# A change to a kernel

A Trainium2 kernel in raw Bass. Each change is traced through the code before it is run; then its result is given, and at the end why.

## The inputs

The reference program's inputs, by name, type and shape:

~~~text
L0_attn_x: float32 [2, 1024, 128]
L0_attn_w_qkv: float32 [128, 384]
L0_attn_w_out: float32 [128, 128]
L0_attn_head_scales: float32 [8]
L0_ffn_norm1_w: float32 [128]
L0_ffn_norm2_w: float32 [128]
L0_ffn_Wq: float32 [128, 128]
L0_ffn_Wdkv: float32 [64, 128]
L0_ffn_Wuk: float32 [128, 64]
L0_ffn_Wuv: float32 [128, 64]
L0_ffn_Wo: float32 [128, 128]
L0_ffn_ln_g: float32 [64]
L0_ffn_ln_b: float32 [64]
L0_ffn_gate_w: float32 [4, 128]
L0_ffn_gate_b: float32 [4]
L0_ffn_W1: float32 [4, 512, 128]
L0_ffn_b1: float32 [4, 512]
L0_ffn_W2: float32 [4, 128, 512]
L0_ffn_b2: float32 [4, 128]
~~~

## The kernel

This version passes the check below. Parts that the changes do not touch are left out, as marked.

~~~python
from contextlib import ExitStack
import numpy as np
import concourse.bass as bass
from concourse import mybir
F32 = mybir.dt.float32
BF16 = mybir.dt.bfloat16
I32 = mybir.dt.int32
ALU = mybir.AluOpType
ACT = mybir.ActivationFunctionType
AX_X = mybir.AxisListType.X
P = 128
B, T, C = 2, 1024, 128
NT = B * T // P
TB = T // P
NB = B * T // 512
HG = 4
VW = 32
E, HID = 4, 512
HC = HID // P
LAT = 64
SLOTS = 3
VSLOTS = 2
PSLOTS = 4
PARTS = 3
NEG = -1.0e30
class Attention:
    def __init__(self, n, hd, products, scale):
        self.n, self.hd, self.products, self.scale = n, hd, products, scale
        self.heads = C // hd
        self.gb = self.heads // HG
        self.groups = B * self.gb
        self.gw = HG * hd
        self.kprod = len(products) * hd
ATT = [Attention(0, 16, [(0, 0), (0, 1), (1, 0), (1, 1), (0, 2), (2, 0)], 16 ** -0.5),
       Attention(1, 8, [(0, 0), (0, 1), (1, 0), (1, 1), (0, 2), (2, 0), (1, 2), (2, 1)], 8 ** -0.5)]
KMAX = 96
KEXP = KMAX + 3
GROUPS = [(at, g) for at in ATT for g in range(at.groups)]
NF = len(GROUPS)
def exp_steps():
    out = []
    for qb in range(T // 512):
        for j in [*range(4 * qb, 4 * qb + 4), *range(4 * qb)]:
            lo = max(0, (j - 4 * qb) * P)
            out.append((qb, j, lo, 512 - lo, j >= 4 * qb))
    return out
STEPS = exp_steps()
NS = len(STEPS)
END = [max(s for s in range(NS) if STEPS[s][0] == qb) for qb in range(T // 512)]
def exp_units():
    out = []
    for s, (_, _, _, n, _) in enumerate(STEPS):
        nh = min(HG, 512 // n)
        out += [(s, h, nh) for h in range(0, HG, nh)]
    return out
UNITS = exp_units()
NU = len(UNITS)
LAST_UNIT = [max(v for v in range(NU) if UNITS[v][0] == s) for s in range(NS)]
MASKED = [s for s in range(NS) if STEPS[s][4]]
NM = len(MASKED)
def max_units():
    out = []
    for i in range(TB):
        for c in range(i // 4 + 1):
            w = min(512, (i + 1) * P - 512 * c)
            nh = min(HG, 512 // w)
            out += [(i, c, h, nh, w) for h in range(0, HG, nh)]
    return out
MAXES = max_units()
NX = len(MAXES)
assert NX % 2 == 0 and NS % PSLOTS == 0
LAG = 2
SCB, SCN = 0, 2
SIDE = [2, 3]
PVB = 4
MAXB, MAXN = 5, 3
def split_block(M):
    return M // 8, M // 4 % 2, M // 2 % 2, M % 2
def backbone():
    out = []
    for u in range(NX):
        out.append((-1 + u / (NX + 6), ("max", 0, u)))
    out += [(-0.1, ("combine", 0)), (-0.09, ("turnmax", 0)), (-0.08, ("rows", 0))]
    taken = [NX] + [0] * NF
    later = []
    total = HG * sum(st[3] for st in STEPS)
    for F in range(NF + 1):
        passed = 0
        def add(step, w=0):
            nonlocal passed
            pos = F + passed / total
            out.append((pos, step))
            passed += w
            for e in later:
                e[0] -= 1
            while later and later[0][0] <= 0:
                out.append((pos, later.pop(0)[1]))
            for G in range(F + 1, min(F + 3, NF)):
                lo, hi = MAX_LATE if G == ATT[0].groups else (max(MAX_SPREAD[0], 1 - G), MAX_SPREAD[1])
                while taken[G - 1] == NX and taken[G] < min(NX, int(NX * (F + passed / total - (G - 1) - lo) / (hi - lo))):
                    out.append((pos, ("max", G, taken[G])))
                    taken[G] += 1
                    if taken[G] == NX:
                        out.append((pos, ("combine", G)))
                        for wait, what in ((2, "turnmax"), (2, "rows")):
                            later.append([wait, (what, G)])
                        later.sort(key=lambda e: e[0])
        def product(s):
            if s >= LAG or F:
                G, r = (F, s - LAG) if s >= LAG else (F - 1, s - LAG + NS)
                add(("pv", G, r))
                if r in END:
                    q = END.index(r)
                    for wait, what in ((1, "evac"), (3, "turn")):
                        later.append([wait, (what, G, q)])
                    later.sort(key=lambda e: e[0])
        for s in range(NS if F < NF else LAG):
            units = [v for v in range(NU) if UNITS[v][0] == s] if F < NF else []
            for v in units:
                add(("scores", F, v), UNITS[v][2] * STEPS[s][3])
                if v == units[min(1, len(units) - 1)]:
                    product(s)
            if not units:
                product(s)
            elif STEPS[s][4]:
                out.append((out[-1][0], ("mask", F, s)))
    out += [(NF + 0.5, e[1]) for e in later]
    return out
MAX_SPREAD = (-0.13, 0.84)
MAX_LATE = (0.48, 0.88)
def before_first(b):
    out = [("feed", "x", b, 0), ("feat", "x", b, 0), ("feed", "x", b, 1), ("feat", "x", b, 1)]
    M0 = 4 * b
    for m in range(M0, M0 + 5):
        if m < M0 + 4:
            out.append(("proj", m, 0))
        if m > M0:
            out.append(("mid", m - 1))
        if m < M0 + 4:
            out.append(("hi", m))
        if m > M0:
            out += [("lo", m - 1), ("store", m - 1)]
            if m - 1 == 1:
                out.append(("load", 0, 0))
        if m < M0 + 4:
            out.append(("r1", m))
    for i in range(2):
        out += [("v_proj", 0, b, i), ("v_out", 0, b, i)]
    return out
def root(of, b, blocks):
    return [("root", of, b, blocks, part) for part in range(4)]
def rms(n, b, blocks):
    out = [("square", n, b, i) for i in blocks] + [("square_sum", n, b, i) for i in blocks]
    out += root(f"rms{n}", b, blocks) + [("hat", n, b, i) for i in blocks]
    for i in blocks:
        if n:
            out.append(("x12", b, i))
        out += [("feed", f"hat{n}", b, i), ("feat", f"hat{n}", b, i)]
    return out
def output(n, b, blocks):
    out = []
    for i in blocks:
        out += [("feed", f"att{n}", b, i), ("feat", f"att{n}", b, i)]
    for i in blocks:
        out += [("y", n, b, i), ("residual", n, b, i)]
    return out
def both(kind, *args):
    return [(kind, *args, i) for i in range(2)]
def between(b):
    out = output(0, b, (0, 1))
    out += both("moments", 0, b) + root("x1", b, (0, 1)) + both("layer_norm", 0, b)
    out += rms(0, b, (0, 1))
    M0 = 8 + 4 * b
    tail = {}
    def block(m):
        rest = tail.pop(m - 1, [])
        own = [("proj", m, 0), ("rotate", m, 0), ("proj", m, 1), ("rotate", m, 1), ("rotated", m)]
        tail[m] = [("hi", m), ("r1", m), ("mid", m), ("lo", m), ("store", m)]
        mixed = []
        for k in range(5):
            mixed.append(own[k])
            mixed += rest[k:k + 1]
        return mixed + ([("load", ATT[0].groups, 0)] if m == 10 else [])
    out += [("latent", b, 0), ("lat_copy", b, 0), ("latent", b, 1), ("lat_copy", b, 1)]
    q0 = block(M0)
    roots = root("latent", b, (0, 1))
    out += q0[:1] + [("lat_moments", b, 0)] + q0[1:3] + [("lat_moments", b, 1)] + q0[3:4] + roots[:2] + q0[4:] + roots[2:]
    q1 = block(M0 + 1)
    out += q1[:3] + both("lat_norm", b) + q1[3:]
    for i in range(2):
        out += [("lat_turn", b, i), ("lat_feat", b, i)]
    out += block(M0 + 2) + block(M0 + 3)
    v = []
    for i in range(2):
        v += [("v_proj", 1, b, i), ("v_out", 1, b, i)]
    last = tail.pop(M0 + 3)
    for k in range(5):
        out += [last[k]] + v[k:k + 1]
    return out
def ready(b, blocks):
    out = output(1, b, blocks) + rms(1, b, blocks)
    for i in blocks:
        out += [("gate", b, i), ("pick", b, i)]
    return out
def experts(b, i):
    out = []
    for c in range(E * HC + 2):
        if c < E * HC:
            out += [("hidden", b, i, c), ("relu", b, i, c)]
        if c % HC == 1 and c > HC:
            e = c // HC - 1
            out += [("expert", b, i, e, t) for t in range(4)] + [("pick_up", b, i, e)]
    return out + [("moments", 2, b, i)] + root("result", b, (i,)) + [("layer_norm", 2, b, i), ("out", b, i)]
READER = {"feed": "feat", "y": "residual", "latent": "lat_copy", "lat_turn": "lat_feat", "v_proj": "v_out",
          "gate": "pick", "hidden": "relu", "expert": "pick_up"}
LONG = {"layer_norm": 1.5, "hat": 2.0, "lat_norm": 2.0, "moments": 1.5, "pick": 1.5}
def spread(steps, first, last):
    total, passed, out = sum(LONG.get(s[0], 1.0) for s in steps), 0, []
    for s in steps:
        out.append((first + (last - first) * passed / total, s))
        passed += LONG.get(s[0], 1.0)
    return out
def loads(position, F):
    return [(position, ("load", F, k)) for k in range(2)]
def schedule():
    out = backbone()
    out += spread(before_first(0), -3, -2) + loads(-2, 0)[1:]
    out += spread(before_first(1), -1.5, -0.5) + [(-1.0, ("copy_v", 0)), *loads(-0.45, 1)]
    out += loads(0.02, 2) + loads(1.02, 3)
    out += [(0.05, ("weights",)), (0.7, ("partners",)), (0.6, ("b2_parts",))]
    out += [(-1.005 + 0.7 * F, ("pads", F)) for F in range(SLOTS)]
    out += spread(between(0), *BETWEEN[0]) + loads(BETWEEN[0][1], 4)[1:] + loads(BETWEEN[0][1], 5)
    out += spread(between(1), *BETWEEN[1])
    for F in range(6, NF):
        out += loads(F - 2 + 0.02, F)
    out += [(F - 1 + 0.4, ("copy_v", F)) for F in range(1, NF)]
    out += [(F - 2 + 0.1, ("zeros", F)) for F in range(ATT[0].groups, ATT[0].groups + SLOTS)]
    out += spread(ready(0, (0, 1)) + experts(0, 0) + experts(0, 1), *AFTER)
    out += spread(ready(1, (0,)), *LAST) + [(12.9, ("quiet",))]
    out += spread(experts(1, 0), 13, 14) + spread(ready(1, (1,)), 13, 13.7) + spread(experts(1, 1), 14, 15)
    return [s for _, s in sorted(out, key=lambda e: e[0])]
BETWEEN = [(2.21, 3.2), (4.21, 5.95)]
AFTER = (8.21, 11.8)
LAST = (11.81, 12.4)
SCHEDULE = schedule()
def plan():
    nth, bank_of, freed_by, turn_of = {}, {}, {}, {}
    seen, reader = {}, {}
    banks, nth_use = list(range(8)), {}
    for s in SCHEDULE:
        kind = s[0]
        seen[kind] = seen.get(kind, 0) + 1
        assert s not in nth
        nth[s] = seen[kind]
        if s == ("load", 0, 1):
            banks = [0, 1] + SIDE
        elif s == ("load", 2, 0):
            banks = SIDE
        elif kind == "quiet":
            banks = list(range(8))
        if kind == "expert" and s[4]:
            bank_of[s] = bank_of[s[:4] + (0,)]
        elif kind in READER or kind == "proj":
            bank = min((b for b in banks if b not in reader or reader[b] in nth), key=lambda b: nth_use.get(b, -1))
            nth_use[bank] = len(nth)
            bank_of[s] = bank
            if bank in reader:
                freed_by[s] = reader[bank]
            if kind == "proj":
                reader[bank] = ("r1", s[1]) if s[1] < 8 else ("rotate", s[1], s[2])
            else:
                reader[bank] = (READER[kind],) + s[1:4]
        if kind == "feed" and s[1][:3] == "att":
            assert ("turn", ATT[0].groups * int(s[1][3]) + ATT[int(s[1][3])].gb * (s[2] + 1) - 1, s[3]) in nth, s
        if kind in ("max", "turn", "turnmax"):
            turn_of[s] = len(turn_of) + 1
    return nth, bank_of, freed_by, turn_of
NTH, BANK_OF, FREED_BY, TURN_OF = plan()
STEP_KINDS = sorted({s[0] for s in SCHEDULE})
def nth(*step):
    return NTH[step]
def build(nc, a, out):
    ctx = ExitStack()
    with ctx:
        def sb(name, shape, dt=F32):
            return ctx.enter_context(nc.sbuf_tensor(name, shape, dt))
        def sem(name):
            return ctx.enter_context(nc.semaphore(name))
        ps = ctx.enter_context(nc.psum_tensor("ps", [P, 8, 512], F32))
        ident = sb("ident", [P, P])
        identb = sb("identb", [P, P], BF16)
        cmask = sb("cmask", [P, HG, P], BF16)
        w_qkv = sb("w_qkv", [P, 3 * C])
        w_out = sb("w_out", [P, C])
        hs = sb("hs", [P, 8])
        sign = sb("sign", [P, 8, 3])
        geo = sb("geo", [P, 8, 3])
        geot = sb("geot", [P, 8])
        geou = sb("geou", [P, 8])
        wk = sb("wk", [P, C])
        norm_w = sb("norm_w", [P, 2])
        wq2 = sb("wq2", [P, 2, C])
        wdkv = sb("wdkv", [P, LAT])
        wuk = sb("wuk", [LAT, 2, C])
        wuv = sb("wuv", [LAT, C])
        wo = sb("wo", [P, C])
        ln_gb = sb("ln_gb", [LAT, 2])
        gate_w = sb("gate_w", [P, E])
        gate_b = sb("gate_b", [P, E])
        cos = sb("cos", [P, T])
        sin = sb("sin", [P, T])
        w1 = sb("w1", [P, E * HID])
        b1 = sb("b1", [P, E * HC])
        w2 = sb("w2", [P, E * HC, C])
        b2p = sb("b2p", [3, E * C], BF16)
        ones3 = sb("ones3", [3, P], BF16)
        x0 = sb("x0", [P, NT, C])
        x1 = sb("x1", [P, NT, C])
        xn = sb("xn", [P, NT, C])
        feat = sb("feat", [P, B * T])
        att = sb("att", [P, TB, B * C])
        stats = sb("stats", [P, NT, 6])
        mv = sb("mv", [P, NT, 2])
        rstd = sb("rstd", [P, 5, NT])
        parts = sb("parts", [P, PARTS, 3, 512], BF16)
        vall = sb("vall", [P, B * T])
        work = sb("work", [P, 2 * HC * 512])
        hid = work[:, :].rearrange("p (s c n) -> p s c n", s=2, c=HC)
        rest = work[:, 0:1024].rearrange("p (s n) -> p s n", s=2)
        rope = work[:, 1024:2560].rearrange("p (s n) -> p s n", s=3)
        lat = work[:, 2560:3072].rearrange("p (t l) -> p t l", l=LAT)
        latT = work[0:LAT, 3072:4096]
        b2, b2r = rope[0:1, 0, :], rope[0:1, 1, :]
        b2s = parts[0:1, 2, :, :]
        qs = sb("qs", [P, SLOTS, HG, T], BF16)
        ks = sb("ks", [P, SLOTS, HG, T], BF16)
        vs = sb("vs", [P, VSLOTS, TB, HG * VW])
        pr = sb("pr", [P, PSLOTS, HG, 512])
        ot = sb("ot", [P, 2, 512])
        rc = sb("rc", [P, 2, 4, HG])
        mparts = sb("mparts", [P, SLOTS, HG, TB, 2])
        nmax = sb("nmax", [P, SLOTS, HG * TB])
        nrow = sb("nrow", [HG * TB, 2, P])
        nparts = sb("nparts", [HG * TB, SLOTS, 3, P], BF16)
        logit = sb("logit", [P, NT, E])
        lmax = sb("lmax", [P, NT])
        eq = sb("eq", [P, NT, E])
        onehot = sb("onehot", [P, NT, E])
        used = sb("used", [P, 2, NT])
        scr = [[nc.dram_tensor(f"scr{n}{k}", [3, B, C, T], BF16, kind="Internal").ap() for k in "qk"]
               for n in range(2)]
        done = {k: sem("done_" + k) for k in STEP_KINDS if k not in (
            "scores", "max", "store", "load", "rows", "out", "quiet", "weights", "turn", "turnmax",
            "b2_parts", "combine")}
        x_in = [sem(f"x_in{n}") for n in range(NB)]
        wqkv_in, geo_in, w_in, cs_in, moe_in, b2_in = (
            sem(n) for n in ("wqkv_in", "geo_in", "w_in", "cs_in", "moe_in", "b2_in"))
        made = sem("made")
        dchain, gchain = sem("dchain"), sem("gchain")
        wk_made, b2_split, b2_moved = sem("wk_made"), sem("b2_split"), sem("b2_moved")
        scored, exped = sem("scored"), sem("exped")
        given, taken = sem("given"), sem("taken")
        combined = sem("combined")
        ns_hi, ns_mid, np_ready = sem("ns_hi"), sem("ns_mid"), sem("np_ready")
        rc_done = sem("rc_done")
        stored = [sem(f"stored{i}") for i in range(PARTS)]
        qk_in = [sem(f"qk_in{i}") for i in range(SLOTS)]
        rows_in, out_done = sem("rows_in"), sem("out_done")
        block = ctx.enter_context(nc.Block())
        def loaded(F):
            return sum(32 * len(GROUPS[G][0].products) for G in range(F % SLOTS, F + 1, SLOTS))
        def stored_value(M):
            return 16 * (M // PARTS + 1)
        def scores_at(F, v):
            s, _, nh = UNITS[v]
            bank = ps[:, SCB + (F * NU + v) % SCN, 0:nh * STEPS[s][3]]
            return bank.rearrange("p (h n) -> p h n", h=nh)
        def turn_bank(*step):
            return ps[:, MAXB + TURN_OF[step] % MAXN, :]
        def maxes_at(F, u):
            _, _, _, nh, w = MAXES[u]
            return turn_bank("max", F, u)[:, 0:nh * w].rearrange("p (h w) -> p h w", h=nh)
        def by_group(at, b):
            return vall[:, b * T:(b + 1) * T].rearrange("p (g i w) -> p g i w", g=at.gb, i=TB)
        def side(*step):
            return ps[:, BANK_OF[step], :]
        def tiles(t, b, i):
            return t[:, block_tiles(b, i), :]
        def block_tiles(b, i):
            return slice(TB * b + 4 * i, TB * b + 4 * i + 4)
        def columns(b, i):
            return slice(b * T + i * 512, b * T + i * 512 + 512)
        @block.sync
        def _(sp):
            x_view = a["x"].rearrange("b (t p) c -> p (b t) c", p=P)
            for n in range(NB):
                sp.dma_start(x0[:, 4 * n:4 * n + 4, :], x_view[:, 4 * n:4 * n + 4, :]).then_inc(x_in[n], 16)
                if n == 0:
                    sp.dma_start(w_qkv[:, :], a["w_qkv"]).then_inc(wqkv_in, 16)
                    sp.dma_start(hs[:, :], a["hs"]).then_inc(geo_in, 16)
                    sp.dma_start(sign[:, :, :], a["sign"].rearrange("p (h j) -> p h j", j=3)).then_inc(geo_in, 16)
            def weights():
                for dst, src in [(w_out[:, :], "w_out"), (wq2[:, 0, :], "WqT"), (wdkv[:, :], "WdkvT"),
                                 (wuk[:, 0, :], "WukT"), (wuv[:, :], "WuvT"), (wo[:, :], "WoT"),
                                 (norm_w[:, 0:1], "norm1"), (norm_w[:, 1:2], "norm2"),
                                 (ln_gb[:, 0:1], "ln_g"), (ln_gb[:, 1:2], "ln_b"),
                                 (gate_w[:, :], "gateT"), (gate_b[:, :], "gate_b")]:
                    sp.dma_start(dst, a[src]).then_inc(w_in, 16)
                sp.dma_start(b2, a["b2"]).then_inc(b2_in, 16)
                sp.dma_start(cos[:, :], a["cos"]).then_inc(cs_in, 16)
                sp.dma_start(sin[:, :], a["sin"]).then_inc(cs_in, 16)
                for dst, src in [(w1[:, :], "W1T"), (w2[:, :, :], "W2T"), (b1[:, :], "b1T")]:
                    sp.dma_start(dst, a[src]).then_inc(moe_in, 16)
            def move_b2():
                sp.wait_ge(b2_split, 3)
                for p in range(3):
                    sp.dma_start(b2p[p:p + 1, :], b2s[:, p, :]).then_inc(b2_moved, 16)
            def store(M):
                n, b, k, i = split_block(M)
                sp.wait_ge(done["lo"], nth("lo", M))
                dst = scr[n][k][:, b, :, i * 512:(i + 1) * 512]
                sp.dma_start(dst.rearrange("a c t -> c a t"), parts[:, M % PARTS, :, :]).then_inc(stored[M % PARTS], 16)
            def load(F, k):
                at, g = GROUPS[F]
                first = 8 * at.n + 4 * (g // at.gb) + 2 * k
                for M in range(first, first + 2):
                    sp.wait_ge(stored[M % PARTS], stored_value(M))
                if F >= SLOTS:
                    sp.wait_ge(scored, (F - SLOTS + 1) * NU)
                for j, pair in enumerate(at.products):
                    src = scr[at.n][k][pair[k]].rearrange("b c t -> (b c) t")[g * at.gw:(g + 1) * at.gw, :]
                    sp.dma_start((qs, ks)[k][j * at.hd:(j + 1) * at.hd, F % SLOTS, :, :],
                                 src.rearrange("(h d) t -> d h t", d=at.hd)).then_inc(qk_in[F % SLOTS], 16)
            def rows(F):
                sp.wait_ge(np_ready, F + 1)
                for p in range(3):
                    sp.dma_start(qs[KMAX + p:KMAX + p + 1, F % SLOTS, :, :].rearrange("a h t -> a (h t)"),
                                 nparts[:, F % SLOTS, p, :]).then_inc(rows_in, 16)
            o_view = out.rearrange("b (t p) c -> p (b t) c", p=P)
            for kind, *args in SCHEDULE:
                if kind == "store":
                    store(*args)
# ... lines 443 to 456 left out
        def _(pool):
# ... lines 458 to 475 left out
            def pads(slot):
                pool.wait_ge(*before)
                pool.memset(ks[KMAX:KEXP, slot, :, :], 1.0).then_inc(done["pads"], 1)
                pool.wait_ge(done["pads"], nth("pads", slot))
            def zeros(F):
                pool.wait_ge(scored, (F - SLOTS + 1) * NU)
                pool.wait_ge(*before)
                pool.memset(qs[ATT[1].kprod:KMAX, F % SLOTS, :, :], 0.0).then_inc(done["zeros"], 1)
                pool.wait_ge(done["zeros"], nth("zeros", F))
            def copy_v(F):
                at, g = GROUPS[F]
                b = g // at.gb
                pool.wait_ge(done["v_out"], nth("v_out", at.n, b, 1))
                if F >= VSLOTS:
                    pool.wait_ge(done["pv"], nth("pv", F - VSLOTS, NS - 1))
                dst = vs[:, F % VSLOTS, :, :].rearrange("p t (h v) -> p t h v", v=VW)[:, :, :, 1:1 + at.hd]
                src = by_group(at, b)[:, g % at.gb, :, :].rearrange("p i (h d) -> p i h d", h=HG)
                pool.tensor_copy(dst, src).then_inc(done["copy_v"], 1)
            def mask(F, s):
                p = pr[:, s % PSLOTS, :, 0:P]
                pool.wait_ge(exped, nth("scores", F, LAST_UNIT[s]))
                pool.affine_select(out=p, in_=p, compare_op=ALU.is_ge, fill=0.0, base=0,
                                   pattern=[[0, HG], [1, P]], channel_multiplier=-1).then_inc(done["mask"], 1)
            for step in SCHEDULE:
# ... lines 500 to 508 left out
                elif kind == "rotated":
                    M, = args
# ... lines 511 to 514 left out
                elif kind == "r1" and args[0] >= 8:
                    M, = args
# ... lines 517 to 520 left out
                elif kind == "lo" and args[0] >= 4:
                    M, = args
# ... lines 523 to 543 left out
        def _(pe):
            def wait_bank(*step):
                if step in FREED_BY:
                    reader = FREED_BY[step]
                    pe.wait_ge(done[reader[0]], nth(*reader))
# ... lines 549 to 602 left out
            def turn(F, q):
                pe.wait_ge(done["evac"], nth("evac", F, q))
                pe.wait_ge(taken, TURN_OF["turn", F, q] - MAXN)
                bank = turn_bank("turn", F, q)
                for t in range(4):
                    last = pe.transpose(bank[:, t * P:(t + 1) * P], ot[:, q, t * P:(t + 1) * P], ident[:, :])
                last.then_inc(given, 1)
            def turn_max(F):
                pe.wait_ge(combined, F + 1)
                pe.wait_ge(taken, TURN_OF["turnmax", F] - MAXN)
                pe.transpose(turn_bank("turnmax", F)[0:HG * TB, 0:P], nmax[:, F % SLOTS, :], ident[:, :]).then_inc(given, 1)
            def feed(src, b, i):
# ... lines 615 to 617 left out
                elif src[:3] == "att":
                    at = ATT[int(src[3])]
                    F = GROUPS.index((at, at.gb * (b + 1) - 1))
# ... lines 621 to 646 left out
            def by_tiles(step, src, weight, width=C):
                wait_bank(*step)
                for t in range(4):
                    last = pe.matmul(side(*step)[:, t * width:(t + 1) * width], src[:, t * P:(t + 1) * P], weight,
                                     start=True, stop=True)
                last.then_inc(done[step[0]], 1)
            def expert(b, i, e, t):
                to = side("expert", b, i, e, t)[:, t * P:(t + 1) * P]
                wait_bank("expert", b, i, e, t)
                pe.wait_ge(done["relu"], nth("relu", b, i, e * HC + HC - 1))
                pe.matmul(to, ones3[0:3, :], b2p[0:3, e * C:(e + 1) * C], start=True, stop=False, skip_group_check=True)
                for c in range(HC):
                    last = pe.matmul(to, hid[:, e % 2, c, t * P:(t + 1) * P], w2[:, e * HC + c, :],
                                     start=False, stop=(c == HC - 1), skip_group_check=True)
                last.then_inc(done["expert"], 1)
# ... lines 662 to 722 left out
        def _(act):
            for step in SCHEDULE:
# ... lines 725 to 746 left out
                elif kind == "hi":
                    M, = args
# ... lines 749 to 757 left out
                elif kind == "mid":
                    M, = args
                    act.wait_ge(done["r1"], nth("r1", M))
                    act.copy(parts[:, M % PARTS, 1, :], rest[:, M % 2, :]).then_inc(done["mid"], 1)
                elif kind == "v_out":
# ... lines 763 to 765 left out
                    if n == 1:
                        F = ATT[0].gb * (b + 1) - 1
# ... lines 768 to 799 left out
        def _(dve):
            linked = [0]
            def link(ins):
                linked[0] += 1
                ins.then_inc(dchain, 1)
                dve.wait_ge(dchain, linked[0])
            def combine(F):
                dve.wait_ge(taken, TURN_OF["max", F, NX - 1])
                dve.tensor_reduce(nmax[:, F % SLOTS, :], mparts[:, F % SLOTS, :, :, :].rearrange("p h i c -> p (h i) c"),
                                  AX_X, ALU.max, negate=True).then_inc(combined, 1)
            def split_max(F):
                index = TURN_OF["turnmax", F]
                src, np = turn_bank("turnmax", F)[0:HG * TB, 0:P], nparts[:, F % SLOTS, :, :]
                dve.wait_ge(given, index)
                dve.tensor_copy(np[:, 0, :], src).then_inc(ns_hi, 1)
                dve.wait_ge(ns_hi, F + 1)
                dve.tensor_tensor(nrow[:, 0, :], src, np[:, 0, :], ALU.subtract).then_inc(taken, 1)
                dve.wait_ge(taken, index)
                dve.tensor_copy(np[:, 1, :], nrow[:, 0, :]).then_inc(ns_mid, 1)
                dve.wait_ge(ns_mid, F + 1)
                dve.tensor_tensor(np[:, 2, :], nrow[:, 0, :], np[:, 1, :], ALU.subtract).then_inc(np_ready, 1)
            def normalise(F, q):
                at, g = GROUPS[F]
                src = turn_bank("turn", F, q).rearrange("p (t h v) -> p t h v", t=4, h=HG)
                dve.wait_ge(given, TURN_OF["turn", F, q])
                dve.reciprocal(rc[:, q, :, :], src[:, :, :, 0]).then_inc(rc_done, 1)
                dve.wait_ge(rc_done, 2 * F + q + 1)
                dst = att[:, 4 * q:4 * q + 4, g * at.gw:(g + 1) * at.gw].rearrange("p i (h d) -> p i h d", h=HG)
                w = rc[:, q, :, :].unsqueeze(3).broadcast_to([P, 4, HG, at.hd])
                dve.tensor_tensor(dst, src[:, :, :, 1:1 + at.hd], w, ALU.mult).then_inc(taken, 1)
            def moments(src, tiles):
                for t in tiles:
                    last = dve.bn_stats(stats[:, t, :], src(t))
                link(last)
                for t in tiles:
                    last = dve.bn_aggr(mv[:, t, :], stats[:, t, :])
                return last
# ... lines 837 to 857 left out
            def b2_parts():
                dve.wait_ge(b2_in, 16)
                dve.wait_ge(stored[2], stored_value(5))
                dve.tensor_copy(b2s[:, 0, :], b2).then_inc(b2_split, 1)
                dve.wait_ge(b2_split, 1)
                link(dve.tensor_tensor(b2r, b2, b2s[:, 0, :], ALU.subtract))
                dve.tensor_copy(b2s[:, 1, :], b2r).then_inc(b2_split, 1)
                dve.wait_ge(b2_split, 2)
                dve.tensor_tensor(b2s[:, 2, :], b2r, b2s[:, 1, :], ALU.subtract).then_inc(b2_split, 1)
            def partners():
                dve.wait_ge(w_in, 16 * 12)
                half = ATT[1].hd // 2
                for w in (wq2, wuk):
                    own = w[:, 0, :].rearrange("p (h d) -> p h d", d=2 * half)
                    pair = w[:, 1, :].rearrange("p (h d) -> p h d", d=2 * half)
                    link(dve.tensor_scalar(pair[:, :, 0:half], own[:, :, half:2 * half], -1.0, None, ALU.mult))
                    link(dve.tensor_copy(pair[:, :, half:2 * half], own[:, :, 0:half]))
                dve.engine_nop().then_inc(done["partners"], 1)
# ... lines 876 to 900 left out
            for step in SCHEDULE:
# ... lines 902 to 920 left out
                elif kind == "r1" and args[0] < 8:
                    M, = args
# ... lines 923 to 927 left out
                elif kind == "lo" and args[0] < 4:
                    M, = args
# ... lines 930 to 1001 left out
OUT = ((B, T, C), "float32")
def shape_constants():
    half = ATT[1].hd // 2
    inv = (np.float32(1.0) / np.power(np.float32(10000.0), np.arange(half, dtype=np.float32) / np.float32(half))).astype(np.float32)
    angle = (np.arange(T, dtype=np.float32)[None, :] * inv[:, None]).astype(np.float32)
    angle = np.tile(angle, (C // half, 1))
    signs = np.array([[(i >> 2 & 1) * 2 - 1, (i >> 1 & 1) * 2 - 1, (i & 1) * 2 - 1] for i in range(8)], np.float32)
    return {"cos": np.cos(angle), "sin": np.sin(angle), "sign": np.tile(signs.reshape(1, 24), (P, 1))}
def kernel(L0_attn_x, L0_attn_w_qkv, L0_attn_w_out, L0_attn_head_scales, L0_ffn_norm1_w, L0_ffn_norm2_w,
# ... lines 1011 to 1028 left out
    for name, value in given.items():
        v = np.ascontiguousarray(value)
        arrays[f"in_{name}"] = v
        aps[name] = nc.dram_tensor(f"in_{name}", v.shape, mybir.dt.from_np(v.dtype), kind="ExternalInput").ap()
    out = nc.dram_tensor("out_0", OUT[0], F32, kind="ExternalOutput").ap()
# ... lines 1034 to 1037 left out
~~~

## The check

Each version is built for the chip and then run in the instruction-level simulator with its race detector on. The run must end, and the outputs must be finite and agree with the reference within bounds. A version can fail by a data race, a semaphore race, a deadlock, NaN or inf, wrong values, a read of memory that it has not written, or a refusal by the build. The simulator fills memory that was never written with NaN and refuses most reads of bytes that still belong to an earlier tile.

## Change 1, to the kernel above

~~~diff
--- before.py
+++ after.py
@@ -126,8 +126,8 @@
                 out.append((out[-1][0], ("mask", F, s)))
     out += [(NF + 0.5, e[1]) for e in later]
     return out
-MAX_SPREAD = (-0.13, 0.84)
-MAX_LATE = (0.48, 0.88)
+MAX_SPREAD = (-0.2, 0.78)
+MAX_LATE = (0.48, 0.95)
 def before_first(b):
     out = [("feed", "x", b, 0), ("feat", "x", b, 0), ("feed", "x", b, 1), ("feat", "x", b, 1)]
     M0 = 4 * b
~~~

### Trace

1. The diff has one hunk, two constants.
 - `MAX_SPREAD` (-0.13, 0.84) becomes (-0.2, 0.78). It sets when the `max` steps of most groups are emitted in `backbone()`. Touched: turn banks 5..7, `given`, `taken`, `mparts` and, through those groups' `combine`, `turnmax` and `rows`, also `combined`, `np_ready`, `rows_in` and rows KMAX.. of `qs`.
 - `MAX_LATE` (0.48, 0.88) becomes (0.48, 0.95). It does the same for group `ATT[0].groups`, and so moves its `combine`, `turnmax` and `rows`. Touched: `combined`, `np_ready`, `rows_in`, and rows KMAX.. of `qs`.

2. Sizes. ATT[0] has 128/16 = 8 heads, gb = 2, groups = 4. ATT[1] has 16 heads, gb = 4, groups = 8. NF = 12. The n values of STEPS are 512, 384, 256, 128, then 512, 384, 256, 128, then 512 four times, so NS = 12. The sum is 4608 and `total` is 18432. MAXES per i: 1+2+4+4+5+6+8+8 = 38 = NX, which is even as asserted.

3. MAX_SPREAD, first trips. Does `max` for G = 1 or 2 come before its load? G = 1 has lo = max(-0.2, 0) = 0, and its loads are at -0.45. G = 2 may start in F = 0 once passed/total exceeds 0.8 (and `taken[1] == NX`, reached at 0.78); `loads(0.02, 2)` is earlier. This closes.

4. MAX_SPREAD, middle and end. G = F+2 starts near F+0.8. For G = 8 that is 6.8, with loads at 6.02 and `between(1)` ended at 5.95. For G = 11 it is 9.8, loads at 9.02. The load waits `scored` for group G-3, which ends at G-2. The last `max` 11 finishes at 10.78, before `quiet` at 12.9. No order is inverted here.

5. Slot reuse. Could `split_max(F)` overwrite `nparts[:, F % SLOTS]` while `rows(F-3)` still reads it? `turnmax` F follows all scores of group F-3 on PE by position, and DVE waits `given`. Those scores consume the rows, though their waits are in left-out lines of `scores`. The distance stays above one whole group except as examined next.

6. Turn banks. `TURN_OF` is numbered from SCHEDULE itself, `turn` and `turn_max` wait `taken` at index minus MAXN, and DVE increments in the same order. Reordering renumbers consistently.

7. MAX_LATE: loads. `max` 4 starts at 3.48 and `load` 4,1 is at 3.2, so the start is safe.

8. MAX_LATE: end. Does group 4's maximum work finish in time for group 4's scores? In F = 3 the last step (s = 11, n = 512) has four units of weight 512, each 0.0278. Before it passed/total is 16384/18432 = 0.8889. The adds are: unit 0 → 0.9167, unit 1 → 0.9444, `pv` (weight 0), unit 2 → 0.9722, unit 3 → 1.0.
 - At 0.9444: int(38 × 0.4644/0.47) = int(37.55) = 37, so one `max` is missing. The `pv` add gives 37 again.
 - At 0.9722: the value exceeds 38, so `max` 37 is taken and `combine` 4 is emitted. `later.append([wait, (what, G)])` is run with wait 2 for `turnmax` and `rows`.
 - Add of unit 3: `e[0] -= 1` gives 1, and nothing is popped.
 - F = 4, s = 0, first add: `out.append((pos, step))` puts in `("scores", 4, 0)` first, then the wait falls to 0, and `turnmax` 4 and `rows` 4 are popped behind it.

9. Does the final sort repair this? All three have position 4 + 0/18432 = 4.0, and `sorted(..., key=lambda e: e[0])` is stable. The order remains scores(4,0), turnmax(4), rows(4). Under the old 0.88, completion came at 0.8889, with five adds left in F = 3, so both were popped before unit 1 of the last step had passed.

10. Consequence. PE runs SCHEDULE in order, so it meets `scores` 4,0 before `turn_max(4)`. `rows(4)` fills `qs[KMAX:KEXP]` of slot 1, the negated maxima that the product with the ones in `ks` adds. It waits `sp.wait_ge(np_ready, F + 1)`, i.e. 5. That comes only from `split_max(4)`, which waits `given` from `turn_max(4)`, which sits behind the scores on PE. The body of `scores` is left out. `rows_in` exists to announce these rows, and if the scores wait for group 4's 48 increments, PE, DVE and sync form a cycle. Without such a wait, the reads by the units after `scores` 4,0, queued on PE behind `turn_max(4)`, would instead race the DMA.

11. Group 5. In F = 3, after 0.9722, int(38 × 0.1722/0.98) = 6 `max` steps follow in a burst. Loads 5 are at 3.2, so this is harmless.

12. Ranking. The spread change looks sound. The late change moves a producer behind its consumer on the same PE queue, on every schedule. A hang at the first scores of group 4 is forecast; a data race is the alternative only if the unseen lines lack the wait.

Verdict before the run: it deadlocks (chance of passing: 3 in 100).

### Result

The version deadlocked.

~~~text
DeadlockException: Deadlock detected!
simulate(): machine quiescent with 22 timeline(s) still parked — deadlock:
  core 0 I-2204: parked on SemWait { wait: SyncWait { sync_type: semaphore, id: 170, ant_name: Some("rows_in"), wait_mode: sem_ge_imm, wait_value: Some(240), wait_reg: None }, receive_overhead_ns: 12 }
  core 0 I-232: parked on SemWait { wait: SyncWait { sync_type: semaphore, id: 162, ant_name: Some("np_ready"), wait_mode: sem_ge_imm, wait_value: Some(5), wait_reg: None }, receive_overhead_ns: 0 }
  core 0 I-5543: parked on SemWait { wait: SyncWait { sync_type: semaphore, id: 155, ant_name: Some("scored"), wait_mode: sem_ge_imm, wait_value: Some(153), wait_reg: None }, receive_overhead_ns: 8 }
  core 0 I-573: parked on SemWait { wait: SyncWait { sync_type: semaphore, id: 156, ant_name: Some("exped"), wait_mode: sem_ge_imm, wait_value: Some(156), wait_reg: None }, receive_overhead_ns: 35 }
  core 0 I-7194: parked on SemWait { wait: SyncWait { sync_type: semaphore, id: 157, ant_name: Some("given"), wait_mode: sem_ge_imm, wait_value: Some(209), wait_reg: None }, receive_overhead_ns: 7 }
[cut]
~~~

## Trying a fix

Steps 8 to 10 found it. `rows_in` 240 is 48 times five groups; `scored` 153 is group 4's first unit, `np_ready` 5 is `rows(4)`, and `given` 209 is group 4's `turnmax`. The printed message is cut. `MAX_LATE` must complete group 4 by 0.9444.

~~~diff
--- before.py
+++ after.py
@@ -128,5 +128,5 @@
     return out
 MAX_SPREAD = (-0.2, 0.78)
-MAX_LATE = (0.48, 0.95)
+MAX_LATE = (0.48, 0.94)
 def before_first(b):
     out = [("feed", "x", b, 0), ("feat", "x", b, 0), ("feed", "x", b, 1), ("feat", "x", b, 1)]
~~~

At 17408/18432, 38 × 0.4644/0.46 exceeds 38, so `combine` 4 is emitted after unit 1. The `pv` and unit 2 adds use up the wait of 2, and `turnmax` and `rows` precede unit 3 and `scores` 4,0. The end stays later than 0.88, and the spread is kept. Five maxima of group 5 now come in one burst; their loads are earlier. The risk left is a fault of the spread change that the deadlock hid. Chance of passing: 93 in 100.

The patched version passed the check.

The run confirms that the earlier end removes the deadlock and that no second fault shows with the whole spread change kept; it was not run on a chip. The patch cures the order and gives up 0.01 of the later end. One add of group 3 remains as slack. No printed assertion in `plan()` or `backbone()` checks that a group's `turnmax` precedes its first scores on PE, so a later edit of the constant can repeat the fault.

## Why change 1 failed

The deciding rule is that a producer queued on one in-order stream behind a consumer that waits for its result, directly or through other engines, can never release it. It comes from the order of SCHEDULE on PE and from the semaphore waits in the message. Before the change, three adds of group 3 still followed after `turnmax` 4 and `rows` 4 were popped. On a chip the same semaphore cycle would hang.

The trace in hindsight. Step 8 decided it, counting one add left after `combine` 4, and step 9 closed the tie in the sort. Step 10's cycle rested on a wait in the left-out `scores`; the message's wait on `rows_in` supports that it exists, and the run ended in the deadlock, not in the alternative race. Step 9 has one false detail: "both were popped before unit 1 of the last step had passed". Under 0.88 the wait reaches 0 in unit 1's own add, after `out.append((pos, step))` and `passed += w`, so both land directly behind unit 1, with three adds of group 3 still to come. In the patched version they land behind unit 2, with one add to come. Step 5's slot reuse also leaned on unseen lines and is no part of the result.

To carry over. When a tuning constant moves work in a generated schedule, count the delayed steps that follow its last item and check that each is emitted before the first step on its own engine that waits for its result, directly or through other engines, including how ties in position are ordered.
